# Rebalancing of LayerNorm sums and first-block normalisation scaling across the Vector, Pool, Scalar and Tensor engines, with a finer final output store

A Trainium2 kernel in raw Bass for eight cores, reviewed for correctness before it was run.

## The reference

~~~python
import numpy as np
import jax
import jax.numpy as jnp
def _softmax(x, axis=-1):
    return jax.nn.softmax(x, axis=axis)
def _gelu(x):
    return jax.nn.gelu(x, approximate=True)
def _silu(x):
    return jax.nn.silu(x)
def _sigmoid(x):
    return jax.nn.sigmoid(x)
def _layernorm(x, axis=-1, eps=1e-5):
    m = jnp.mean(x, axis=axis, keepdims=True)
    v = jnp.var(x, axis=axis, keepdims=True)
    return (x - m) / jnp.sqrt(v + eps)
def _scatter_add(tgt, idx, src, axis=0):
    return tgt.at[idx].add(src)
def _segment_sum(src, seg, n):
    return jax.ops.segment_sum(src, seg, n)
kernel_name = 'mk_seq_preln_d1_jaxref_1024_ffd16d'
def setup_inputs(seed: int = 0):
    np.random.seed(seed)
    _w = jnp.asarray
    def _L0_attn_setup():
        import jax, jax.numpy as jnp
        import numpy as np
        HEADS = 16
        key = jax.random.key(seed)
        k1, k2, k3 = jax.random.split(key, 3)
        B, N, C = (4, 4096, 1024)
        x = jax.random.normal(k1, (B, N, C), dtype=jnp.float32)
        w_qkv = jax.random.normal(k2, (3 * C, C), dtype=jnp.float32) * C ** (-0.5)
        w_proj = jax.random.normal(k3, (C, C), dtype=jnp.float32) * C ** (-0.5)
        b_proj = jnp.zeros((C,), dtype=jnp.float32)
        return {'x': x, 'w_qkv': w_qkv, 'w_proj': w_proj, 'b_proj': b_proj}
    _L0_attn_in = _L0_attn_setup()
    def _L0_ffn_setup():
        import jax, jax.numpy as jnp
        import numpy as np
        B, S, D = (4, 2048, 1024)
        N_EXPERTS, EXPERT_SIZE = (16, 256)
        WIDTH = N_EXPERTS * EXPERT_SIZE
        key = jax.random.key(seed)
        k_x, k_w1, k_w2, k_g = jax.random.split(key, 4)
        x = jax.random.normal(k_x, (B, S, D), dtype=jnp.float32)
        w1 = jax.random.normal(k_w1, (D, WIDTH), dtype=jnp.float32) / np.sqrt(D).astype(np.float32)
        b1 = jnp.zeros((WIDTH,), dtype=jnp.float32)
        w2 = jax.random.normal(k_w2, (WIDTH, D), dtype=jnp.float32) / np.sqrt(WIDTH).astype(np.float32)
        b2 = jnp.zeros((D,), dtype=jnp.float32)
        return {'x': x, 'w1': w1, 'b1': b1, 'w2': w2, 'b2': b2}
    _L0_ffn_in = _L0_ffn_setup()
    _d = {
        "L0_attn_x": _L0_attn_in["x"],
        "L0_attn_w_qkv": _L0_attn_in["w_qkv"],
        "L0_attn_w_proj": _L0_attn_in["w_proj"],
        "L0_attn_b_proj": _L0_attn_in["b_proj"],
        "L0_ffn_w1": _L0_ffn_in["w1"],
        "L0_ffn_b1": _L0_ffn_in["b1"],
        "L0_ffn_w2": _L0_ffn_in["w2"],
        "L0_ffn_b2": _L0_ffn_in["b2"],
    }
    _x0 = _d["L0_attn_x"]
    _d["L0_attn_x"] = jax.random.normal(jax.random.fold_in(jax.random.key(seed), 1), (8, 4096, 1024), dtype=_x0.dtype)
    del _x0
    return _d
def reference(L0_attn_x, L0_attn_w_qkv, L0_attn_w_proj, L0_attn_b_proj, L0_ffn_w1, L0_ffn_b1, L0_ffn_w2, L0_ffn_b2):
    def _L0_attn_ref(x, w_qkv, w_proj, b_proj):
        import jax, jax.numpy as jnp
        import numpy as np
        HEADS = 16
        B, N, C = x.shape
        H = HEADS
        D = C // H
        qkv = x @ w_qkv.T
        q, k, v = jnp.split(qkv, 3, axis=-1)
        def to_bhdn(t):
            return t.reshape(B, N, H, D).transpose(0, 2, 3, 1)
        q = jax.nn.relu(to_bhdn(q))
        k = jax.nn.relu(to_bhdn(k))
        v = to_bhdn(v)
        eps = jnp.finfo(q.dtype).eps
        ksum = k.sum(axis=-1)
        z = 1.0 / (jnp.einsum('bhd,bhdn->bhn', ksum, q) + eps)
        context = jnp.einsum('bhdn,bhen->bhde', v, k)
        out = jnp.einsum('bhde,bhen->bhdn', context, q)
        out = out * z[:, :, None, :]
        out = out.transpose(0, 3, 1, 2).reshape(B, N, C)
        return out @ w_proj.T + b_proj
    def _L0_ffn_ref(x, w1, b1, w2, b2):
        import jax, jax.numpy as jnp
        import numpy as np
        B, S, D = (4, 2048, 1024)
        N_EXPERTS, EXPERT_SIZE = (16, 256)
        WIDTH = N_EXPERTS * EXPERT_SIZE
        h = jax.nn.relu(jnp.einsum('bsd,dw->bsw', x, w1) + b1)
        return jnp.einsum('bsw,wd->bsd', h, w2) + b2
    x = L0_attn_x
    x = x + _L0_attn_ref(_layernorm(x, axis=-1), L0_attn_w_qkv, L0_attn_w_proj, L0_attn_b_proj)
    x = x + _L0_ffn_ref(_layernorm(x, axis=-1), L0_ffn_w1, L0_ffn_b1, L0_ffn_w2, L0_ffn_b2)
    return x
~~~

## The kernel before

This version passed the check below.

Parts that the change does not touch are left out, as marked.

~~~python
import numpy as np
from contextlib import ExitStack
import concourse.bass as bass
import concourse.mybir as mybir
from concourse.bass_utils import run_bass_kernel_spmd
F32 = mybir.dt.float32
BF16 = mybir.dt.bfloat16
AF = mybir.ActivationFunctionType
ALU = mybir.AluOpType
B = 8
N = 4096
C = 1024
CK = C // 128
W = 4096
WK = W // 128
NB = 512
NBLK = N // NB
NSUB = NB // 128
NT = N // 128
NQ = 4
QW = WK // NQ
EPS_LN = 1e-5
EPS_Z = float(np.finfo(np.float32).eps)
KB = 1024
# ... lines 25 to 32 left out
def gkv(i, s, jt):
    if i == 0:
        return 16 + 4 * jt + s
    if i == 1:
        return 32 + 4 * s + jt
    if i < 5:
        return 24 * i + 8 + 4 * s + jt
    return (124, 141, 158)[i - 5] + 4 * s + jt
def gbank(g):
    return g % 8 if g < 16 else g % 4
def gfree(g):
    return g - 7 if g < 20 else g - 3
def fold_by_vector(f):
    return f % 4 == 3
def evicted_by_vector(f):
    return (f + 1) // 4
def evicted_by_scalar(f):
    return f + 1 - (f + 1) // 4
def scaled_by_vector(b, c):
    return b == 0 and c in (3, 6)
def scaled_by_pool(b, c):
    return sum(not scaled_by_vector(0, k) for k in range(c + 1)) if b == 0 else 8 * b + c - 1
NG = 192
NPRE = 2
def build_nc():
    nc = bass.Bass("TRN2", target_bir_lowering=False)
    xb_h = nc.dram_tensor("xb", [NBLK, 128, CK, NB], F32, kind="ExternalInput")
    wq_h = nc.dram_tensor("wq", [128, CK, C], F32, kind="ExternalInput")
    wkv_h = nc.dram_tensor("wkv", [4, 128, CK, 512], F32, kind="ExternalInput")
    wp_h = nc.dram_tensor("wp", [128, CK, C], F32, kind="ExternalInput")
    bprojc_h = nc.dram_tensor("bprojc", [128, CK], F32, kind="ExternalInput")
    w1_h = nc.dram_tensor("w1", [8, 128, CK, 512], F32, kind="ExternalInput")
    b1c_h = nc.dram_tensor("b1c", [128, WK], F32, kind="ExternalInput")
    w2_h = nc.dram_tensor("w2", [NQ, 128, QW, C], F32, kind="ExternalInput")
    b2c_h = nc.dram_tensor("b2c", [128, CK], F32, kind="ExternalInput")
    outb_h = nc.dram_tensor("outb", [NBLK, 128, CK, NB], F32, kind="ExternalOutput")
    qsc = nc.dram_tensor("qsc", [NBLK, 128, CK, NB], BF16, kind="Internal")
# ... lines 70 to 78 left out
    with st:
        def S(name):
            return st.enter_context(nc.semaphore(name))
# ... lines 82 to 85 left out
        O_WK = 64 * KB
        O_WV = 80 * KB
        O_WP = 96 * KB
        O_WQ = 112 * KB
        O_KV = 128 * KB
        O_XA = 144 * KB
        O_L0 = 160 * KB
        O_L1 = 168 * KB
        O_QO = 176 * KB
        O_T = 184 * KB
        O_KA = 200 * KB
        O_D = 204 * KB
        O_SQ = 206 * KB
        O_C = 207 * KB
# ... lines 100 to 118 left out
        var = AT("var", [128, NB], F32, O_T + 10 * KB)
        rstd = AT("rstd", [128, NB], F32, O_T + 12 * KB)
        tmp = [AT("tmp0", [128, NB], F32, O_T + 14 * KB), AT("tmp1", [128, NB], F32, O_D)]
        x0f = AT("x0f", [128, CK, NB], F32, O_W1)
        xc0 = AT("xc0", [128, CK, NB], BF16, O_W1 + 16 * KB)
        sqp = AT("sqp", [128, NPRE, CK, NB], BF16, O_W1 + 24 * KB)
        tmpp = AT("tmpp", [128, 3, NB], F32, O_W1 + 40 * KB)
        nm0 = AT("nm0", [128, NB], F32, O_W1 + 46 * KB)
        x1f = AT("x1f", [128, CK, NB], F32, O_W1 + 48 * KB)
        kacc = AT("kacc", [128, C], F32, O_KA)
        khl = AT("khl", [128, 2, C], BF16, O_T + 8 * KB)
        ctxbd = AT("ctxbd", [128, CK, 128], BF16, O_T + 12 * KB)
        w2_sb = [AT("w2_0", [128, QW, C], BF16, O_WK), AT("w2_1", [128, QW, C], BF16, O_WV),
                 AT("w2_2", [128, QW, C], BF16, O_WP), AT("w2_3", [128, QW, C], BF16, O_WQ)]
        m_raw = AT("m_raw", [128, CK, C], BF16, O_WK)
        m_sb = AT("m_sb", [128, CK, C], BF16, O_KV)
        x1 = [AT("x1a", [128, CK, NB], F32, O_XA), AT("x1b", [128, CK, NB], F32, O_L1)]
        h = AT("h", [128, QW, NB], BF16, O_L0)
        qz = AT("qz", [128, CK, NB], BF16, O_T)
        hl2 = AT("hl2", [128, 4, NB], BF16, O_T)
        tmp2 = AT("tmp2", [128, 2, NB], F32, O_T + 4 * KB)
        ln2 = AT("ln2", [128, CK, NB], BF16, O_T + 8 * KB)
        dsum = AT("dsum", [128, NB], F32, O_KA)
        zt = AT("zt", [128, NB], F32, O_KA + 2 * KB)
        dhl = AT("dhl", [128, 2, NB], BF16, O_D)
        sumx2 = AT("sumx2", [128, NB], F32, O_KA)
        sums2 = AT("sums2", [128, NB], F32, O_KA + 2 * KB)
        var2 = AT("var2", [128, NB], F32, O_KA)
        rstd2 = AT("rstd2", [128, NB], F32, O_KA + 2 * KB)
        sq2 = AT("sq2", [128, NB], BF16, O_SQ)
        onesA = AT("onesA", [128, 128], BF16, O_C)
        bprojc = AT("bprojc_sb", [128, CK], F32, O_C + 256)
        b1c = AT("b1c_sb", [128, WK], F32, O_C + 288)
        b2c = AT("b2c_sb", [128, CK], F32, O_C + 416)
        epsA = AT("epsA", [128, 1], F32, O_C + 448)
# ... lines 154 to 157 left out
        PB = [st.enter_context(nc.psum_tensor(f"PB{k}", [128, 512], F32)) for k in range(8)]
        PSX = PB[6]
        PSS = PB[7]
# ... lines 161 to 220 left out
        s_pm = S("s_pm")
        s_pmv = S("s_pmv")
        s_lnx2 = S("s_lnx2")
        s_mmf1 = S("s_mmf1")
        s_hev = S("s_hev")
        s_mmf2 = S("s_mmf2")
        s_oev = S("s_oev")
        s_ost = [S("s_ost0"), S("s_ost1")]
        s_dve = S("s_dve")
        s_act = S("s_act")
        n_dve = [0]
        n_act = [0]
        def dve_then(inst):
            inst.then_inc(s_dve, 1)
            n_dve[0] += 1
            nc.vector.wait_ge(s_dve, n_dve[0])
        def act_then(inst):
            inst.then_inc(s_act, 1)
            n_act[0] += 1
            nc.scalar.wait_ge(s_act, n_act[0])
        def tensor_program():
            T = nc.tensor
            def stats_tile(i, c):
                if i >= 1:
                    T.wait_ge(s_rown, i)
                T.wait_ge(s_cast, 8 * i + c + 1)
                T.matmul(PSX[:, :], onesA[:, :], xc0[:, c, :] if i == 0 else xa[:, 1, c, :],
                         start=(c == 0), stop=(c == CK - 1))
                T.wait_ge(s_sqp, 8 * i + c + 1)
                mm = T.matmul(PSS[:, :], onesA[:, :], sqp[:, i, c, :],
                              start=(c == 0), stop=(c == CK - 1))
                if c == CK - 1:
                    mm.then_inc(s_mmst, 1)
            def stats(i):
                T.wait_ge(s_shl, i - NPRE + 1)
                if i == NPRE:
                    T.wait_ge(s_gev, 16)
                T.wait_ge(s_lnx, 8 * i)
                T.matmul(PSX[:, :], onesA[:, :], hl[:, 0, :], start=True, stop=False)
                T.matmul(PSX[:, :], onesA[:, :], hl[:, 1, :], start=False, stop=True)
                T.matmul(PSS[:, :], onesA[:, :], hl[:, 2, :], start=True, stop=False)
                T.matmul(PSS[:, :], onesA[:, :], hl[:, 3, :],
# ... lines 263 to 279 left out
            def qproj(i, j):
# ... lines 281 to 289 left out
                mm.then_inc(s_mmg, 1)
            def kvproj(i, s, first, last):
                if s == 0 and first == 0:
                    T.wait_ge(s_lnx, 8 * i + 8)
# ... lines 294 to 314 left out
            def ksums():
                T.wait_ge(s_khl, 1)
                T.wait_ge(s_lnx, 8 * NBLK)
                for j in range(CK):
                    for k in range(2):
# ... lines 320 to 362 left out
            def stats2(b):
                T.wait_ge(s_shl2, b + 1)
                if b >= 1:
                    T.wait_ge(s_lnx2, 8 * b)
                T.matmul(PSX[:, :], onesA[:, :], hl2[:, 0, :], start=True, stop=False)
                T.matmul(PSX[:, :], onesA[:, :], hl2[:, 1, :], start=False, stop=True)
                T.matmul(PSS[:, :], onesA[:, :], hl2[:, 2, :], start=True, stop=False)
                T.matmul(PSS[:, :], onesA[:, :], hl2[:, 3, :],
                         start=False, stop=True).then_inc(s_mmst2, 1)
            def ffn1_first():
                T.wait_ge(s_w1, 16 * 8)
                for c in range(CK):
                    T.wait_ge(s_lnx2, c + 1)
                    for w in range(4):
                        if c == 0:
# ... lines 378 to 382 left out
            def ffn1(b, k, wl):
# ... lines 384 to 389 left out
                for c in range(CK):
                    if w == 0:
                        T.wait_ge(s_lnx2, 8 * b + c + 1)
                    mm = T.matmul(PB[n % 2][:, :], w1_sb[:, w // 4, c, (w % 4) * 128:(w % 4 + 1) * 128],
                                  ln2[:, c, :], start=(c == 0), stop=(c == CK - 1))
                mm.then_inc(s_mmf1, 1)
            def ffn2(b, k, d):
# ... lines 397 to 399 left out
                if m >= 2:
                    T.wait_ge(s_oev, m - 1)
                for wl in range(QW):
                    if d == 0:
                        T.wait_ge(s_hev, WK * b + QW * k + wl + 1)
                    mm = T.matmul(PB[2 + m % 2][:, :],
                                  w2_sb[k][:, wl, d * 128:(d + 1) * 128], h[:, wl, :],
# ... lines 407 to 417 left out
            for jt in range(4):
                for s in range(NSUB):
                    kvproj(0, s, jt, jt + 1)
                    if jt == 3 and s >= 1:
                        context(s - 1)
            for s in range(NSUB):
                kvproj(1, s, 0, 2)
                if s == 1:
                    stats(2)
                kvproj(1, s, 2, 4)
                context(NSUB + s - 1)
            for i in range(NPRE, NBLK):
                if i < 5:
                    for j in range(CK):
                        qproj(i, j)
                elif i == 5:
                    for j in range(4):
                        qproj(5, j)
                else:
                    qproj(5, i - 2)
                for s in range(NSUB):
                    kvproj(i, s, 0, 3)
                    if i in (5, 6) and s == 1:
                        stats(i + 1)
                    kvproj(i, s, 3, 4)
                    context(NSUB * i + s - 1)
                    if i < 5 and s == 0:
                        stats(i + 1)
            qproj(7, 0)
            context(NT - 1)
            ksums()
            qproj(7, 1)
            for r in range(4):
                for f in range(4 * r, 4 * r + 4):
                    fold(f)
                qproj(7, 2 + r)
# ... lines 454 to 466 left out
            for b in range(NBLK):
                nxt = b + 1
                for k in range(NQ):
                    for wl in range(QW):
# ... lines 471 to 474 left out
                        else:
                            ffn1(b, k, wl)
                    if k == 2 and nxt < NBLK:
                        proj(nxt)
                    for d in range(CK):
                        ffn2(b, k, d)
                        if k == 1 and nxt < NBLK and d == 4:
                            den(nxt)
                        if k == 2 and nxt < NBLK and d == 4:
                            stats2(nxt)
        def scalar_program():
            A = nc.scalar
            def square_direct(i, c):
                if i == 0:
                    A.wait_ge(s_x0[c], 16)
                    A.activation(sqp[:, 0, c, :], x0f[:, c, :], AF.Square).then_inc(s_sqp, 1)
                else:
                    A.wait_ge(s_x1f[c], 16)
                    A.activation(sqp[:, 1, c, :], x1f[:, c, :], AF.Square).then_inc(s_sqp, 1)
            def square(i, c):
                n = 8 * (i - NPRE) + c
                if c == 0:
                    A.wait_ge(s_xa[i % 2], 16 * (i // 2))
                if n >= 2:
                    A.wait_ge(s_sadd, n - 1)
                A.activation(xsq[:, n % 2, :], xa[:, i % 2, c, :], AF.Square).then_inc(s_sqp, 1)
            def rows(i):
                A.wait_ge(s_mmst, i + 1)
                if i >= 1:
                    A.wait_ge(s_lnx, 8 * i)
                A.activation(var[:, :], PSX[:, :], AF.Square, scale=1.0 / C).then_inc(s_msq, 1)
                A.wait_ge(s_rowv, i + 1)
                act_then(A.activation(var[:, :], var[:, :], AF.Ln, bias=epsA[:, 0:1]))
                A.activation(rstd[:, :], var[:, :], AF.Exp, scale=-0.5).then_inc(s_rstd, 1)
            def evict_q(i, j):
                g = gq(i, j)
                hf = j // 4
                A.wait_ge(s_mmg, g + 1)
                if i == 1:
                    if j == 0:
                        A.wait_ge(s_lnx, 8)
                    dst = qpre[:, hf, j % 4, :]
                elif 2 * i + hf >= 13:
                    if (i, j) == (7, 0):
                        A.wait_ge(s_mmg, gkv(7, 3, 3) + 1)
                    dst = qlate[:, 2 * i + hf - 13, j % 4, :]
                else:
                    if i >= 2 and j % 4 == 0:
                        A.wait_ge(s_qst[hf], 16 * (i - 1))
                    dst = qout[:, hf, j % 4, :]
                A.activation(dst, PB[gbank(g)][:, :], AF.Relu).then_inc(s_gev, 1)
# ... lines 526 to 551 left out
            def zrecip(b):
# ... lines 553 to 555 left out
                else:
                    A.wait_ge(s_lnx2, 8 * b)
                A.activation(zt[:, :], PB[4][:, :], AF.Ln, bias=epsZ[:, 0:1]).then_inc(s_zln, 1)
                A.wait_ge(s_zln, b + 1)
                A.activation(zt[:, :], zt[:, :], AF.Exp, scale=-1.0).then_inc(s_z, 1)
            def square2(b, j):
                A.wait_ge(s_x1, 8 * b + j + 1)
                if 8 * b + j >= 1:
                    A.wait_ge(s_sadd2, 8 * b + j)
                A.activation(sq2[:, :], x1[b % 2][:, j, :], AF.Square).then_inc(s_sq2, 1)
            def rows2(b):
                A.wait_ge(s_mmst2, b + 1)
                A.activation(var2[:, :], PSX[:, :], AF.Square, scale=1.0 / C).then_inc(s_msq2, 1)
                A.wait_ge(s_rowv2, b + 1)
                act_then(A.activation(var2[:, :], var2[:, :], AF.Ln, bias=epsA[:, 0:1]))
                A.activation(rstd2[:, :], var2[:, :], AF.Exp, scale=-0.5).then_inc(s_rstd2, 1)
            def evict_h(b, k, wl):
                n = WK * b + QW * k + wl
                A.wait_ge(s_mmf1, n + 1)
                if wl == 0 and n >= QW:
                    A.wait_ge(s_mmf2, WK * b + QW * k)
                bank = n if n < 4 else n % 2
                A.activation(h[:, wl, :], PB[bank][:, :], AF.Relu,
                             bias=b1c[:, QW * k + wl:QW * k + wl + 1]).then_inc(s_hev, 1)
            A.wait_ge(s_ones, 1)
            A.activation(warm[:, :], epsA[:, :], AF.Ln)
# ... lines 582 to 604 left out
            for i in range(NPRE, NBLK):
# ... lines 606 to 618 left out
                for s in range(NSUB):
                    for jt in range(4):
# ... lines 621 to 623 left out
                        if i == 5 and s == 3:
                            if jt < 2:
                                square(7, jt)
                            elif jt == 2:
                                square(7, 2)
                            else:
                                square(7, 3)
                                square(7, 4)
                        if i == 6 and s == 0 and jt == 0:
                            square(7, 7)
                        if i in (5, 6) and s == 1 and jt == 2:
                            rows(i + 1)
                    if i < 5 and s == 0:
                        rows(i + 1)
            evict_q(7, 0)
            context_out()
            evict_q(7, 1)
            for r in range(4):
                for f in range(4 * r, 4 * r + 4):
                    if not fold_by_vector(f):
                        evict_fold(f)
                evict_q(7, 2 + r)
# ... lines 646 to 659 left out
            for b in range(NBLK):
                nxt = b + 1
                for k in range(NQ):
                    for wl in range(QW):
                        evict_h(b, k, wl)
                    if k == 1 and nxt < NBLK:
                        zrecip(nxt)
                    if k == 2 and nxt < NBLK:
                        for j in range(CK):
                            square2(nxt, j)
                        rows2(nxt)
        def vector_program():
            V = nc.vector
            def cast(i, c):
                if i == 0:
                    V.wait_ge(s_x0[c], 16)
                    V.tensor_copy(xc0[:, c, :], x0f[:, c, :]).then_inc(s_cast, 1)
                else:
                    V.wait_ge(s_x1f[c], 16)
                    V.tensor_copy(xa[:, 1, c, :], x1f[:, c, :]).then_inc(s_cast, 1)
            def sums_of(i):
                n = i - NPRE
                V.wait_ge(s_xa[i % 2], 16 * (i // 2))
                for c in range(CK):
                    if c == 0:
                        V.wait_ge(s_sqp, 8 * i + 1)
                        V.tensor_copy(sums[:, :], xsq[:, 0, :]).then_inc(s_sadd, 1)
                        continue
                    if i >= 6:
                        pass
                    elif c == 1:
                        V.tensor_tensor(sumx[:, :], xa[:, i % 2, 0, :], xa[:, i % 2, 1, :],
                                        ALU.add).then_inc(s_xadd, 1)
                    else:
                        V.wait_ge(s_xadd, 7 * n + c - 1)
                        V.tensor_tensor(sumx[:, :], sumx[:, :], xa[:, i % 2, c, :],
                                        ALU.add).then_inc(s_xadd, 1)
                    V.wait_ge(s_sqp, 8 * i + c + 1)
                    V.wait_ge(s_sadd, 8 * n + c)
                    V.tensor_tensor(sums[:, :], sums[:, :], xsq[:, c % 2, :],
                                    ALU.add).then_inc(s_sadd, 1)
                V.wait_ge(s_xadd, 7 * n + 7)
                V.wait_ge(s_sadd, 8 * n + 8)
                V.wait_ge(s_mmst, i)
                V.tensor_copy(hl[:, 0, :], sumx[:, :])
                dve_then(V.tensor_copy(hl[:, 2, :], sums[:, :]))
                V.tensor_tensor(hl[:, 1, :], sumx[:, :], hl[:, 0, :], ALU.subtract)
                V.tensor_tensor(hl[:, 3, :], sums[:, :], hl[:, 2, :],
                                ALU.subtract).then_inc(s_shl, 1)
            def rows(i):
                V.wait_ge(s_msq, i + 1)
                V.scalar_tensor_tensor(var[:, :], PSS[:, :], 1.0 / C, var[:, :],
                                       ALU.mult, ALU.subtract).then_inc(s_rowv, 1)
                V.wait_ge(s_rstd, i + 1)
                V.scalar_tensor_tensor(nm0[:, :] if i < NPRE else PSX[:, :], PSX[:, :], -1.0 / C,
                                       rstd[:, :], ALU.mult, ALU.mult).then_inc(s_rown, 1)
            def scale_direct(i, c):
# ... lines 717 to 720 left out
            def shift_direct(i, c):
                V.wait_ge(s_pa1, 8 * i + c + 1)
                V.tensor_tensor(lnx[i][:, c, :], tmpp[:, c % 3, :], nm0[:, :],
                                ALU.add).then_inc(s_lnx, 1)
            def apply_direct(i):
                scale_direct(i, 0)
# ... lines 727 to 737 left out
            def apply(i):
# ... lines 739 to 741 left out
                for c in range(CK):
# ... lines 743 to 745 left out
                    V.tensor_tensor(lnx[i][:, c, :], tmp[c % 2][:, :], PSX[:, :],
                                    ALU.add).then_inc(s_lnx, 1)
            def ksum_split():
                V.wait_ge(s_lnx, 8 * NBLK)
                V.memset(ctxbd[:, :, :], 0.0)
                V.wait_ge(s_kacc, NT)
# ... lines 752 to 756 left out
            def ksum_out():
                V.wait_ge(s_mmD, 1)
                V.tensor_copy(kperm[:, :], PSX[:, 0:CK]).then_inc(s_D, 1)
            def evict_fold(f):
                V.wait_ge(s_mmfold, f + 1)
                V.tensor_copy(m_raw[:, f // 2, (f % 2) * 512:(f % 2 + 1) * 512],
                              PB[4 + f % 4][:, :]).then_inc(s_mevd, 1)
            def den_sum(b, j):
# ... lines 765 to 770 left out
                else:
                    V.wait_ge(s_dsum, 8 * b + j)
                    V.scalar_tensor_tensor(dsum[:, :], qz[:, j, :], kperm[:, j:j + 1], dsum[:, :],
                                           ALU.mult, ALU.add).then_inc(s_dsum, 1)
            def den_split(b):
                V.wait_ge(s_dsum, 8 * b + 8)
# ... lines 777 to 780 left out
            def qscale(b, p):
                if p == 0:
                    V.wait_ge(s_z, b + 1)
                V.tensor_tensor(qz[:, p, :], qz[:, p, :], zt[:, :], ALU.mult).then_inc(s_qz, 1)
            def sadd2(b, j):
                V.wait_ge(s_sq2, 8 * b + j + 1)
                if j == 0:
                    V.tensor_copy(sums2[:, :], sq2[:, :]).then_inc(s_sadd2, 1)
                else:
                    V.wait_ge(s_sadd2, 8 * b + j)
                    V.tensor_tensor(sums2[:, :], sums2[:, :], sq2[:, :],
                                    ALU.add).then_inc(s_sadd2, 1)
            def residual(b):
                xb = x1[b % 2]
                V.wait_ge(s_xb[b % 2], 16 * (b // 2 + 1))
                V.wait_ge(s_qz, 8 * b + 8)
                for j in range(CK):
                    if b == 0 and j >= 4 and j % 2 == 0:
                        V.wait_ge(s_xb_hi[j // 2 - 2], 16)
                    V.wait_ge(s_mmproj, 8 * b + j + 1)
                    V.scalar_tensor_tensor(xb[:, j, :], PB[4 + j % 2][:, :], bprojc[:, j:j + 1],
                                           xb[:, j, :], ALU.add, ALU.add).then_inc(s_x1, 1)
                    if j >= 1:
                        sadd2(b, j - 1)
                sadd2(b, CK - 1)
            def split_hi(b):
                V.wait_ge(s_xadd2, 7 * b + 7)
                V.wait_ge(s_sadd2, 8 * b + 8)
                V.tensor_copy(hl2[:, 0, :], sumx2[:, :])
                V.tensor_copy(hl2[:, 2, :], sums2[:, :]).then_inc(s_hi2, 1)
            def split_lo(b):
                V.wait_ge(s_hi2, b + 1)
                V.tensor_tensor(hl2[:, 1, :], sumx2[:, :], hl2[:, 0, :], ALU.subtract)
                V.tensor_tensor(hl2[:, 3, :], sums2[:, :], hl2[:, 2, :],
                                ALU.subtract).then_inc(s_shl2, 1)
            def row_var2(b):
                V.wait_ge(s_msq2, b + 1)
                V.scalar_tensor_tensor(var2[:, :], PSS[:, :], 1.0 / C, var2[:, :],
                                       ALU.mult, ALU.subtract).then_inc(s_rowv2, 1)
            def row_shift2(b):
                V.wait_ge(s_rstd2, b + 1)
                V.scalar_tensor_tensor(PSX[:, :], PSX[:, :], -1.0 / C, rstd2[:, :],
                                       ALU.mult, ALU.mult).then_inc(s_rown2, 1)
            def scale2(c):
                V.wait_ge(s_lnx2, c - 1)
                V.tensor_tensor(tmp2[:, c % 2, :], x1[0][:, c, :], rstd2[:, :],
                                ALU.mult).then_inc(s_pmv, 1)
            def shift2(b, c):
                if scaled_by_vector(b, c):
                    V.wait_ge(s_pmv, 1 if c == 3 else 2)
                else:
                    V.wait_ge(s_pm, scaled_by_pool(b, c))
                if c == 0:
                    V.wait_ge(s_rown2, b + 1)
                    if b >= 1:
                        V.wait_ge(s_mmf1, WK * b)
                V.tensor_tensor(ln2[:, c, :], tmp2[:, c % 2, :], PSX[:, :],
                                ALU.add).then_inc(s_lnx2, 1)
            def output(b, k, d):
                m = WK * b + QW * k + d
                xb = x1[b % 2]
                V.wait_ge(s_mmf2, m + 1)
                if k == 0:
                    V.scalar_tensor_tensor(xb[:, d, :], PB[2 + m % 2][:, :], b2c[:, d:d + 1],
                                           xb[:, d, :], ALU.add, ALU.add).then_inc(s_oev, 1)
                else:
                    V.wait_ge(s_oev, m - 7)
                    V.tensor_tensor(xb[:, d, :], xb[:, d, :], PB[2 + m % 2][:, :],
                                    ALU.add).then_inc(s_oev, 1)
            V.memset(onesA[:, :], 1.0)
            V.memset(bones[:, :], 0.0)
            V.memset(epsZ[:, :], EPS_Z)
            V.memset(epsA[:, :], EPS_LN).then_inc(s_ones, 1)
            for c in range(CK):
                cast(0, c)
            rows(0)
            apply_direct(0)
            rows(1)
            apply_direct(1)
            for i in range(NPRE, NBLK):
                sums_of(i)
                rows(i)
                apply(i)
            ksum_split()
            ksum_out()
            for r in range(4):
                den_sum(0, 2 * r)
                den_sum(0, 2 * r + 1)
                if r == 3:
                    den_split(0)
                evict_fold(4 * r + 3)
            for p in range(CK):
                qscale(0, p)
            V.wait_ge(s_cst, 48)
            residual(0)
            split_hi(0)
            split_lo(0)
            row_var2(0)
            row_shift2(0)
            for c in range(CK):
                if scaled_by_vector(0, c + 1):
                    scale2(c + 1)
                shift2(0, c)
            for b in range(NBLK):
                nxt = b + 1
                for k in range(NQ):
                    if nxt < NBLK:
                        if k == 1:
                            for j in range(CK):
                                den_sum(nxt, j)
                            den_split(nxt)
                        if k == 2:
                            for p in range(CK):
                                qscale(nxt, p)
                            residual(nxt)
                        if k == 3:
                            shift2(nxt, 0)
                            shift2(nxt, 1)
                    for d in range(CK):
                        output(b, k, d)
                        if nxt < NBLK:
                            if k == 2 and d == 0:
                                split_hi(nxt)
                            if k == 2 and d == 1:
                                split_lo(nxt)
                            if k == 2 and d == 4:
                                row_var2(nxt)
                            if k == 2 and d == 5:
                                row_shift2(nxt)
                            if k == 3 and d + 2 < CK:
                                shift2(nxt, d + 2)
        def gpsimd_program():
            G = nc.gpsimd
# ... lines 914 to 920 left out
            def ksum(n):
                i, s = n // NSUB, n % NSUB
                G.wait_ge(s_gev, gkv(i, s, 1) + 1)
                if n == 0:
                    G.tensor_copy(kacc[:, :], kt[:, s, :]).then_inc(s_kacc, 1)
                else:
                    G.wait_ge(s_kacc, n)
                    G.tensor_tensor(kacc[:, :], kacc[:, :], kt[:, s, :],
                                    ALU.add).then_inc(s_kacc, 1)
            def xsum(i):
                n = i - NPRE
                G.wait_ge(s_shl, n)
                G.wait_ge(s_xa[i % 2], 16 * (i // 2))
                G.tensor_tensor(sumx[:, :], xa[:, i % 2, 0, :], xa[:, i % 2, 1, :],
                                ALU.add).then_inc(s_xadd, 1)
                for c in range(2, CK):
                    G.wait_ge(s_xadd, 7 * n + c - 1)
                    G.tensor_tensor(sumx[:, :], sumx[:, :], xa[:, i % 2, c, :],
                                    ALU.add).then_inc(s_xadd, 1)
            def xsum2(b):
                xb = x1[b % 2]
                G.wait_ge(s_qz, 8 * b + 8)
                G.wait_ge(s_x1, 8 * b + 2)
                G.tensor_tensor(sumx2[:, :], xb[:, 0, :], xb[:, 1, :],
                                ALU.add).then_inc(s_xadd2, 1)
                for j in range(2, CK):
                    G.wait_ge(s_x1, 8 * b + j + 1)
                    G.wait_ge(s_xadd2, 7 * b + j - 1)
                    G.tensor_tensor(sumx2[:, :], sumx2[:, :], xb[:, j, :],
                                    ALU.add).then_inc(s_xadd2, 1)
            def scale2(b, c):
                if scaled_by_vector(b, c):
                    return
                if c == 0:
                    G.wait_ge(s_rstd2, b + 1)
                if c < 2:
                    G.wait_ge(s_mmst2, b + 1)
                else:
                    G.wait_ge(s_lnx2, 8 * b + c - 1)
                G.tensor_tensor(tmp2[:, c % 2, :], x1[b % 2][:, c, :], rstd2[:, :],
                                ALU.mult).then_inc(s_pm, 1)
            G.dma_start(bprojc[:, :], bprojc_h.ap()).then_inc(s_cst, 16)
            G.dma_start(b1c[:, :], b1c_h.ap()).then_inc(s_cst, 16)
            G.dma_start(b2c[:, :], b2c_h.ap()).then_inc(s_cst, 16)
            G.wait_ge(s_x1f[0], 16)
            for c in range(CK):
                G.dma_start(wq_sb[:, c, :], wq_d[:, c, :]).then_inc(s_wq[c], 16)
            for jt in range(4):
                G.dma_start((wk_sb if jt < 2 else wv_sb)[:, jt % 2, :, :],
                            wkv_d[jt, :, :, :]).then_inc(s_wkv[jt], 16)
            for i in range(NBLK):
                if i + 2 < NBLK:
                    if i >= 1:
                        G.wait_ge(s_lnx, 8 * (i + 1))
                    if i == 1:
                        G.wait_ge(s_qpre[0], 16)
                        G.wait_ge(s_qpre[1], 16)
                    G.dma_start(xa[:, i % 2, :, :], xb_d[i + 2, :, :, :]).then_inc(s_xa[i % 2], 16)
                if 1 <= i < 6:
                    background(2 * i - 2)
                    background(2 * i - 1)
                if i in (5, 6):
                    xsum(i + 1)
                for s in range(NSUB):
                    ksum(NSUB * i + s)
            G.wait_ge(s_m, 16 * CK)
            G.dma_start(w2_sb[0][:, :, :], w2_d[0, :, :, :]).then_inc(s_w2[0], 16)
            G.dma_start(w2_sb[2][:, :, :], w2_d[2, :, :, :]).then_inc(s_w2[2], 16)
            xsum2(0)
            for c in range(CK):
                scale2(0, c)
            for k in range(3):
                G.wait_ge(s_qlate[k], 16)
# ... lines 994 to 996 left out
            G.dma_start(w2_sb[3][:, :, :], w2_d[3, :, :, :]).then_inc(s_w2[3], 16)
            for b in range(1, NBLK):
                xsum2(b)
                for c in range(CK):
                    scale2(b, c)
        def sync_program():
            Y = nc.sync
            def store_q(i, hf):
                Y.wait_ge(s_gev, gq(i, 4 * hf + 3) + 1)
                if i == 1:
                    src, done = qpre[:, hf, :, :], s_qpre[hf]
                elif 2 * i + hf >= 13:
                    src, done = qlate[:, 2 * i + hf - 13, :, :], s_qlate[2 * i + hf - 13]
                else:
                    src, done = qout[:, hf, :, :], s_qst[hf]
                Y.dma_start(qsc_d[i, :, 4 * hf:4 * hf + 4, :], src).then_inc(done, 16)
            def load_q(b):
                if b == 1:
                    Y.wait_ge(s_qpre[0], 16)
                    Y.wait_ge(s_qpre[1], 16)
                elif b < 6:
                    Y.wait_ge(s_qst[0], 16 * max(b, 1))
                    Y.wait_ge(s_qst[1], 16 * max(b, 1))
                elif b == 6:
                    Y.wait_ge(s_qst[0], 16 * 6)
# ... lines 1022 to 1047 left out
            store_q(5, 0)
            Y.wait_ge(s_lnx, 8 * NBLK)
            load_q(0)
            Y.dma_start(x1[0][:, 0:4, :], xb_d[0, :, 0:4, :]).then_inc(s_xb[0], 16)
            for p in range(CK):
                move_m(p)
            Y.wait_ge(s_mmg, gq(7, 7) + 1)
            for k in range(2):
                Y.dma_start(x1[0][:, 4 + 2 * k:6 + 2 * k, :],
                            xb_d[0, :, 4 + 2 * k:6 + 2 * k, :]).then_inc(s_xb_hi[k], 16)
            store_q(7, 0)
# ... lines 1059 to 1063 left out
            Y.wait_ge(s_qst[0], 16 * 6)
            Y.wait_ge(s_qst[1], 16 * 5)
            for b in range(NBLK):
                if b + 1 < NBLK:
                    Y.wait_ge(s_lnx2, 8 * (b + 1))
                    load_q(b + 1)
                if b == 0:
                    load_x(1)
                for hf in range(4):
                    Y.wait_ge(s_oev, WK * b + 3 * QW + 2 * hf + 2)
                    Y.dma_start(outb_d[b, :, 2 * hf:2 * hf + 2, :],
                                x1[b % 2][:, 2 * hf:2 * hf + 2, :]).then_inc(s_ost[b % 2], 16)
                if b + 2 < NBLK:
                    Y.wait_ge(s_ost[b % 2], 64 * (b // 2 + 1))
                    load_x(b + 2)
            Y.wait_ge(s_ost[0], 64 * NBLK // 2)
            Y.wait_ge(s_ost[1], 64 * NBLK // 2)
        tensor_program()
        scalar_program()
        vector_program()
        gpsimd_program()
        sync_program()
    return nc
_NC_CACHE = None
def kernel(L0_attn_x, L0_attn_w_qkv, L0_attn_w_proj, L0_attn_b_proj,
           L0_ffn_w1, L0_ffn_b1, L0_ffn_w2, L0_ffn_b2):
# ... lines 1090 to 1110 left out
    if _NC_CACHE is None:
        _NC_CACHE = build_nc()
# ... lines 1113 to 1124 left out
~~~

## The change

The change shortens two stretches where engines wait on each other. The row sums of blocks 6 and 7 of the first LayerNorm move to the Vector engine, and its first two squares are joined in a single add, so seven increments per block replace eight. For block 0 of the second LayerNorm, Vector scales chunks 0, 2 and 4 through its own buffer `tmp2v`, while Pool scales 1, 3, 5, 6 and 7 through `tmp2` and `tmp2p`. The statistics of blocks 6 and 7 move to other points of the projection loop, the last square-sum of each block after block 0 moves behind an output step, and the last store is split in two so that its first half leaves earlier.

~~~diff
--- before.py
+++ after.py
@@ -48,11 +48,11 @@
     return (f + 1) // 4
 def evicted_by_scalar(f):
     return f + 1 - (f + 1) // 4
 def scaled_by_vector(b, c):
-    return b == 0 and c in (3, 6)
+    return b == 0 and c in (0, 2, 4)
 def scaled_by_pool(b, c):
-    return sum(not scaled_by_vector(0, k) for k in range(c + 1)) if b == 0 else 8 * b + c - 1
+    return (0, 1, 1, 2, 2, 3, 4, 5)[c] if b == 0 else 8 * b + c - 2
 NG = 192
 NPRE = 2
 def build_nc():
     nc = bass.Bass("TRN2", target_bir_lowering=False)
@@ -135,8 +135,10 @@
         x1 = [AT("x1a", [128, CK, NB], F32, O_XA), AT("x1b", [128, CK, NB], F32, O_L1)]
         h = AT("h", [128, QW, NB], BF16, O_L0)
         qz = AT("qz", [128, CK, NB], BF16, O_T)
         hl2 = AT("hl2", [128, 4, NB], BF16, O_T)
+        tmp2v = AT("tmp2v", [128, NB], F32, O_T)
+        tmp2p = AT("tmp2p", [128, NB], F32, O_T + 2 * KB)
         tmp2 = AT("tmp2", [128, 2, NB], F32, O_T + 4 * KB)
         ln2 = AT("ln2", [128, CK, NB], BF16, O_T + 8 * KB)
         dsum = AT("dsum", [128, NB], F32, O_KA)
         zt = AT("zt", [128, NB], F32, O_KA + 2 * KB)
@@ -237,8 +239,13 @@
         def act_then(inst):
             inst.then_inc(s_act, 1)
             n_act[0] += 1
             nc.scalar.wait_ge(s_act, n_act[0])
+        def scaled(b, c):
+            if b >= 1:
+                return tmp2[:, c % 2, :]
+            return (None, tmp2[:, 0, :], None, tmp2[:, 1, :], None, tmp2p[:, :],
+                    tmp2[:, 0, :], tmp2[:, 1, :])[c]
         def tensor_program():
             T = nc.tensor
             def stats_tile(i, c):
                 if i >= 1:
@@ -435,14 +442,14 @@
                         qproj(5, j)
                 else:
                     qproj(5, i - 2)
                 for s in range(NSUB):
-                    kvproj(i, s, 0, 3)
-                    if i in (5, 6) and s == 1:
-                        stats(i + 1)
-                    kvproj(i, s, 3, 4)
+                    kvproj(i, s, 0, 2)
+                    if i == 5 and s == 1:
+                        stats(6)
+                    kvproj(i, s, 2, 4)
                     context(NSUB * i + s - 1)
-                    if i < 5 and s == 0:
+                    if i < 5 and s == 0 or i == 6 and s == 1:
                         stats(i + 1)
             qproj(7, 0)
             context(NT - 1)
             ksums()
@@ -491,14 +498,16 @@
                 else:
                     A.wait_ge(s_x1f[c], 16)
                     A.activation(sqp[:, 1, c, :], x1f[:, c, :], AF.Square).then_inc(s_sqp, 1)
             def square(i, c):
-                n = 8 * (i - NPRE) + c
+                n = i - NPRE
                 if c == 0:
                     A.wait_ge(s_xa[i % 2], 16 * (i // 2))
-                if n >= 2:
-                    A.wait_ge(s_sadd, n - 1)
-                A.activation(xsq[:, n % 2, :], xa[:, i % 2, c, :], AF.Square).then_inc(s_sqp, 1)
+                if c >= 2:
+                    A.wait_ge(s_sadd, 7 * n + max(1, c - 2))
+                elif n >= 1:
+                    A.wait_ge(s_sadd, 7 * n - 1 + c)
+                A.activation(xsq[:, c % 2, :], xa[:, i % 2, c, :], AF.Square).then_inc(s_sqp, 1)
             def rows(i):
                 A.wait_ge(s_mmst, i + 1)
                 if i >= 1:
                     A.wait_ge(s_lnx, 8 * i)
@@ -630,11 +639,11 @@
                                 square(7, 3)
                                 square(7, 4)
                         if i == 6 and s == 0 and jt == 0:
                             square(7, 7)
-                        if i in (5, 6) and s == 1 and jt == 2:
-                            rows(i + 1)
-                    if i < 5 and s == 0:
+                        if i == 5 and s == 1 and jt == 1:
+                            rows(6)
+                    if i < 5 and s == 0 or i == 6 and s == 1:
                         rows(i + 1)
             evict_q(7, 0)
             context_out()
             evict_q(7, 1)
@@ -679,28 +688,25 @@
                     V.tensor_copy(xa[:, 1, c, :], x1f[:, c, :]).then_inc(s_cast, 1)
             def sums_of(i):
                 n = i - NPRE
                 V.wait_ge(s_xa[i % 2], 16 * (i // 2))
-                for c in range(CK):
-                    if c == 0:
-                        V.wait_ge(s_sqp, 8 * i + 1)
-                        V.tensor_copy(sums[:, :], xsq[:, 0, :]).then_inc(s_sadd, 1)
-                        continue
-                    if i >= 6:
-                        pass
-                    elif c == 1:
+                for c in range(1, CK):
+                    if c == 1:
                         V.tensor_tensor(sumx[:, :], xa[:, i % 2, 0, :], xa[:, i % 2, 1, :],
                                         ALU.add).then_inc(s_xadd, 1)
-                    else:
-                        V.wait_ge(s_xadd, 7 * n + c - 1)
-                        V.tensor_tensor(sumx[:, :], sumx[:, :], xa[:, i % 2, c, :],
-                                        ALU.add).then_inc(s_xadd, 1)
+                        V.wait_ge(s_sqp, 8 * i + 2)
+                        V.tensor_tensor(sums[:, :], xsq[:, 0, :], xsq[:, 1, :],
+                                        ALU.add).then_inc(s_sadd, 1)
+                        continue
+                    V.wait_ge(s_xadd, 7 * n + c - 1)
+                    V.tensor_tensor(sumx[:, :], sumx[:, :], xa[:, i % 2, c, :],
+                                    ALU.add).then_inc(s_xadd, 1)
                     V.wait_ge(s_sqp, 8 * i + c + 1)
-                    V.wait_ge(s_sadd, 8 * n + c)
+                    V.wait_ge(s_sadd, 7 * n + c - 1)
                     V.tensor_tensor(sums[:, :], sums[:, :], xsq[:, c % 2, :],
                                     ALU.add).then_inc(s_sadd, 1)
                 V.wait_ge(s_xadd, 7 * n + 7)
-                V.wait_ge(s_sadd, 8 * n + 8)
+                V.wait_ge(s_sadd, 7 * n + 7)
                 V.wait_ge(s_mmst, i)
                 V.tensor_copy(hl[:, 0, :], sumx[:, :])
                 dve_then(V.tensor_copy(hl[:, 2, :], sums[:, :]))
                 V.tensor_tensor(hl[:, 1, :], sumx[:, :], hl[:, 0, :], ALU.subtract)
@@ -801,9 +807,8 @@
                     V.scalar_tensor_tensor(xb[:, j, :], PB[4 + j % 2][:, :], bprojc[:, j:j + 1],
                                            xb[:, j, :], ALU.add, ALU.add).then_inc(s_x1, 1)
                     if j >= 1:
                         sadd2(b, j - 1)
-                sadd2(b, CK - 1)
             def split_hi(b):
                 V.wait_ge(s_xadd2, 7 * b + 7)
                 V.wait_ge(s_sadd2, 8 * b + 8)
                 V.tensor_copy(hl2[:, 0, :], sumx2[:, :])
@@ -821,22 +826,23 @@
                 V.wait_ge(s_rstd2, b + 1)
                 V.scalar_tensor_tensor(PSX[:, :], PSX[:, :], -1.0 / C, rstd2[:, :],
                                        ALU.mult, ALU.mult).then_inc(s_rown2, 1)
             def scale2(c):
-                V.wait_ge(s_lnx2, c - 1)
-                V.tensor_tensor(tmp2[:, c % 2, :], x1[0][:, c, :], rstd2[:, :],
+                V.wait_ge(s_mmst2, 1)
+                V.tensor_tensor(tmp2v[:, :], x1[0][:, c, :], rstd2[:, :],
                                 ALU.mult).then_inc(s_pmv, 1)
             def shift2(b, c):
                 if scaled_by_vector(b, c):
-                    V.wait_ge(s_pmv, 1 if c == 3 else 2)
+                    V.wait_ge(s_pmv, c // 2 + 1)
+                    src = tmp2v[:, :]
                 else:
                     V.wait_ge(s_pm, scaled_by_pool(b, c))
+                    src = scaled(b, c)
                 if c == 0:
                     V.wait_ge(s_rown2, b + 1)
                     if b >= 1:
                         V.wait_ge(s_mmf1, WK * b)
-                V.tensor_tensor(ln2[:, c, :], tmp2[:, c % 2, :], PSX[:, :],
-                                ALU.add).then_inc(s_lnx2, 1)
+                V.tensor_tensor(ln2[:, c, :], src, PSX[:, :], ALU.add).then_inc(s_lnx2, 1)
             def output(b, k, d):
                 m = WK * b + QW * k + d
                 xb = x1[b % 2]
                 V.wait_ge(s_mmf2, m + 1)
@@ -872,15 +878,16 @@
             for p in range(CK):
                 qscale(0, p)
             V.wait_ge(s_cst, 48)
             residual(0)
+            sadd2(0, CK - 1)
             split_hi(0)
             split_lo(0)
             row_var2(0)
             row_shift2(0)
             for c in range(CK):
-                if scaled_by_vector(0, c + 1):
-                    scale2(c + 1)
+                if scaled_by_vector(0, c):
+                    scale2(c)
                 shift2(0, c)
             for b in range(NBLK):
                 nxt = b + 1
                 for k in range(NQ):
@@ -899,8 +906,9 @@
                     for d in range(CK):
                         output(b, k, d)
                         if nxt < NBLK:
                             if k == 2 and d == 0:
+                                sadd2(nxt, CK - 1)
                                 split_hi(nxt)
                             if k == 2 and d == 1:
                                 split_lo(nxt)
                             if k == 2 and d == 4:
@@ -926,18 +934,8 @@
                 else:
                     G.wait_ge(s_kacc, n)
                     G.tensor_tensor(kacc[:, :], kacc[:, :], kt[:, s, :],
                                     ALU.add).then_inc(s_kacc, 1)
-            def xsum(i):
-                n = i - NPRE
-                G.wait_ge(s_shl, n)
-                G.wait_ge(s_xa[i % 2], 16 * (i // 2))
-                G.tensor_tensor(sumx[:, :], xa[:, i % 2, 0, :], xa[:, i % 2, 1, :],
-                                ALU.add).then_inc(s_xadd, 1)
-                for c in range(2, CK):
-                    G.wait_ge(s_xadd, 7 * n + c - 1)
-                    G.tensor_tensor(sumx[:, :], sumx[:, :], xa[:, i % 2, c, :],
-                                    ALU.add).then_inc(s_xadd, 1)
             def xsum2(b):
                 xb = x1[b % 2]
                 G.wait_ge(s_qz, 8 * b + 8)
                 G.wait_ge(s_x1, 8 * b + 2)
@@ -950,15 +948,17 @@
                                     ALU.add).then_inc(s_xadd2, 1)
             def scale2(b, c):
                 if scaled_by_vector(b, c):
                     return
-                if c == 0:
+                if c <= 1:
                     G.wait_ge(s_rstd2, b + 1)
-                if c < 2:
+                if c < 2 or b == 0:
                     G.wait_ge(s_mmst2, b + 1)
-                else:
+                if b == 0 and c >= 6:
+                    G.wait_ge(s_lnx2, (2, 4)[c - 6])
+                elif b >= 1 and c >= 2:
                     G.wait_ge(s_lnx2, 8 * b + c - 1)
-                G.tensor_tensor(tmp2[:, c % 2, :], x1[b % 2][:, c, :], rstd2[:, :],
+                G.tensor_tensor(scaled(b, c), x1[b % 2][:, c, :], rstd2[:, :],
                                 ALU.mult).then_inc(s_pm, 1)
             G.dma_start(bprojc[:, :], bprojc_h.ap()).then_inc(s_cst, 16)
             G.dma_start(b1c[:, :], b1c_h.ap()).then_inc(s_cst, 16)
             G.dma_start(b2c[:, :], b2c_h.ap()).then_inc(s_cst, 16)
@@ -978,10 +978,8 @@
                     G.dma_start(xa[:, i % 2, :, :], xb_d[i + 2, :, :, :]).then_inc(s_xa[i % 2], 16)
                 if 1 <= i < 6:
                     background(2 * i - 2)
                     background(2 * i - 1)
-                if i in (5, 6):
-                    xsum(i + 1)
                 for s in range(NSUB):
                     ksum(NSUB * i + s)
             G.wait_ge(s_m, 16 * CK)
             G.dma_start(w2_sb[0][:, :, :], w2_d[0, :, :, :]).then_inc(s_w2[0], 16)
@@ -1069,16 +1067,22 @@
                     load_q(b + 1)
                 if b == 0:
                     load_x(1)
                 for hf in range(4):
+                    if b == NBLK - 1 and hf == 3:
+                        for d in (6, 7):
+                            Y.wait_ge(s_oev, WK * b + 3 * QW + d + 1)
+                            Y.dma_start(outb_d[b, :, d, :],
+                                        x1[b % 2][:, d, :]).then_inc(s_ost[b % 2], 16)
+                        continue
                     Y.wait_ge(s_oev, WK * b + 3 * QW + 2 * hf + 2)
                     Y.dma_start(outb_d[b, :, 2 * hf:2 * hf + 2, :],
                                 x1[b % 2][:, 2 * hf:2 * hf + 2, :]).then_inc(s_ost[b % 2], 16)
                 if b + 2 < NBLK:
                     Y.wait_ge(s_ost[b % 2], 64 * (b // 2 + 1))
                     load_x(b + 2)
             Y.wait_ge(s_ost[0], 64 * NBLK // 2)
-            Y.wait_ge(s_ost[1], 64 * NBLK // 2)
+            Y.wait_ge(s_ost[1], 64 * NBLK // 2 + 16)
         tensor_program()
         scalar_program()
         vector_program()
         gpsimd_program()
~~~

## The check

The check is the build for the chip, then a run in the instruction-level simulator with its race detector on. The run must end, and the outputs must be finite and agree with the reference within bounds. The ways it can end:

A. it passes
B. a data race: two accesses to the same memory (SBUF, PSUM or DRAM) that nothing orders, a PSUM bank conflict among them
C. a semaphore race: a wait that different increments can meet, or an increment or clear that is not ordered with a wait and can change what the wait sees
D. deadlock or hang: instructions wait on each other for ever, whether the build finds the cycle, the simulator stops, or the run times out
E. NaN or inf turns up in an output or on the way
F. wrong values: finite, but they differ from the reference by more than the check allows
G. a read of memory that was never written or still holds another tile's data, or an access out of bounds
H. the build refuses the kernel: no space, an operand or instruction that the hardware rules do not allow, or a check of the builder such as low-precision accumulation
I. the chip stops the program with an error

## The review, before the run

**`tmp2v`, block 0 (least trusted).** One 2 KiB buffer serves chunks 0, 2 and 4. Vector's order is:
- `scale2(0)`, wait `s_pmv>=1`, `shift2(0,0)` reads `tmp2v`;
- wait `s_pm>=1`, `shift2(0,1)`;
- `scale2(2)` overwrites `tmp2v`.

The only wait in `scale2` is now `V.wait_ge(s_mmst2, 1)`, which was met long before. The wait on `s_pm` is fed by Pool's chunk 1, which depends on `s_rstd2` and `s_mmst2` only. So no wait shows that `shift2(0,0)` has finished reading when `scale2(2)` writes. The same holds for `shift2(0,2)` against `scale2(4)`, since Pool's chunk 3 does not depend on `s_lnx2`.

The removed line `V.wait_ge(s_lnx2, c - 1)` would have given 1 for c=2 and 3 for c=4, exactly the needed counts. Write after write is covered by the `s_pmv` waits; write after read is not.

Elsewhere the file guards such reuse even on one engine. `ksum_split` has Vector wait on its own `s_lnx` before the memset over `tmp0`, and `residual` waits on its own `s_qz`. In-order streaming makes wrong values unlikely. The open question is whether the detector accepts Vector program order for write after read.

**`tmp2v`/`tmp2p` over `hl2`.** They cover O_T to O_T+4K, which is `hl2`. Both writers wait for `s_mmst2>=1`, after the matmuls that read `hl2`. `load_q(1)` waits for `s_lnx2>=8`. Safe.

**Pool slots, block 0.** Chunk 6 reuses `tmp2[0]` after `s_lnx2>=2` (shift 1 done). Chunk 7 reuses `tmp2[1]` after `s_lnx2>=4` (shift 3 done). Safe.

**`s_pm`, `s_pmv`.** Pool makes five increments in block 0: chunks 1, 3, 5, 6, 7 give 1 to 5, matching the tuple. For b>=1, 5+8(b-1)+c+1 = 8b+c-2. Vector's `c // 2 + 1` gives 1, 2, 3. Correct.

**`s_sadd`, `xsq`.** Vector increments seven times per block, reaching 7n+c. For c>=2 the slot was last read at 7n+max(1,c-2). For c=0 and 1 the earlier block's readers are 7n-1 and 7n. All match `square`. Square 2 needs the add of squares 0 and 1, both earlier on Scalar, so no cycle.

**`s_xadd`, `sumx`.** Vector alone now increments, seven per block. Overwriting `sumx` follows the chain `s_shl`, statistics matmuls, `s_msq`, which Vector awaited in `rows(i-1)`. `xa` loads still wait for `s_lnx`.

**Moved statistics.** For block 6, Tensor runs `stats(6)` after jt 0–1 of (5, s=1), and Scalar runs `rows(6)` after jt=1. For block 7 both follow s=1 of i=6. The orders agree. `stats` still waits for `s_shl` and `s_lnx >= 8*i` before rewriting PSX and PSS. The hidden squares of block 6 must precede `rows(6)`; that leaves a small deadlock risk.

**Deferred `sadd2(nxt, 7)`.** Scalar's square 7 needs `s_sadd2 >= 8*nxt+7`, supplied inside `residual`. `split_hi` still follows the eighth add. `output(b,2,0)` needs only the projection and ffn2 work already queued. No cycle.

**Final store.** `s_ost[1]` receives four blocks of 64 plus one extra DMA, 272 in all, matching `64 * NBLK // 2 + 16`. Chunks 6 and 7 wait for their own `s_oev` counts. Safe.

**Operands and numerics.** All new operands start at partition 0, with one PSUM input at most. `sums` stays F32 and the sum is unchanged apart from the fused first step.

Chances: A 41%, B 49%, C 2%, D 4%, E 0.5%, F 1.5%, G 1%, H 1%, I 0%.

Forecast: B.

## The result

The version failed with a data race.

~~~text
RaceCondition: Single-core race (core 0)
WRITE(tmp2v_85) without proper synchronization with prior op READ(tmp2v_85) which is DVE instruction #322, but this WRITE is only synchronized with DVE instructions through #321.
Prior Instruction I-10191 : DVE TensorTensor out=[dt.bfloat16@ln2_88_set:[[4096, 128], [1, 512]]] in=[dt.float32@tmp2v_85_set:[[512, 128], [1, 512]], dt.float32@PB6_set:[[512, 128], [1, 512]]] op=AluOpType.add  update:S[s_lnx2]++1
Current Instruction I-10195 : DVE TensorTensor out=[dt.float32@tmp2v_85_set:[[512, 128], [1, 512]]] in=[dt.float32@x1a_80_set+1024:[[4096, 128], [1, 512]], dt.float32@rstd2_95_set:[[512, 128], [1, 512]]] op=AluOpType.mult  update:S[s_pmv]++1
~~~

## The repair

A later version passed the same check. Against the failing version:

~~~diff
--- before.py
+++ after.py
@@ -821,19 +821,22 @@
             def row_var2(b):
                 V.wait_ge(s_msq2, b + 1)
                 V.scalar_tensor_tensor(var2[:, :], PSS[:, :], 1.0 / C, var2[:, :],
                                        ALU.mult, ALU.subtract).then_inc(s_rowv2, 1)
             def row_shift2(b):
                 V.wait_ge(s_rstd2, b + 1)
                 V.scalar_tensor_tensor(PSX[:, :], PSX[:, :], -1.0 / C, rstd2[:, :],
                                        ALU.mult, ALU.mult).then_inc(s_rown2, 1)
             def scale2(c):
-                V.wait_ge(s_mmst2, 1)
+                if c == 0:
+                    V.wait_ge(s_mmst2, 1)
+                else:
+                    V.wait_ge(s_lnx2, c - 1)
                 V.tensor_tensor(tmp2v[:, :], x1[0][:, c, :], rstd2[:, :],
                                 ALU.mult).then_inc(s_pmv, 1)
             def shift2(b, c):
                 if scaled_by_vector(b, c):
                     V.wait_ge(s_pmv, c // 2 + 1)
                     src = tmp2v[:, :]
                 else:
                     V.wait_ge(s_pm, scaled_by_pool(b, c))
                     src = scaled(b, c)
~~~

## Why

The fault lies in Vector's `scale2` for block 0, where one buffer, `tmp2v`, now serves chunks 0, 2 and 4. The changed body waits only on `V.wait_ge(s_mmst2, 1)`, and then writes `tmp2v[:, :]`.

The Vector loop runs `scale2(c)` for c in (0, 2, 4) just before `shift2(0, c)`. Its code order at the start is:

1. `scale2(0)` writes `tmp2v` and raises `s_pmv` to 1.
2. `shift2(0, 0)` waits for `s_pmv` at 1 and for `s_rown2`. It reads `tmp2v` and PSX, writes `ln2` chunk 0, and raises `s_lnx2` to 1.
3. `shift2(0, 1)` waits for `s_pm` at 1, reads `tmp2[:, 0, :]`, and raises `s_lnx2` to 2.
4. `scale2(2)` waits for `s_mmst2` at 1, which was met earlier, and overwrites `tmp2v`.

No wait between steps 2 and 4 shows that step 2 has completed. `s_pm` at 1 comes from Pool's chunk 1, which waits on `s_rstd2` and `s_mmst2`. Both lie upstream of `shift2(0, 0)`. The wait on `s_pmv` shows that `scale2(0)` finished, so the two writes are ordered. The read between them is not.

The message names this pair. The prior instruction writes `ln2` at offset 0, reads `tmp2v` and `PB6` (PSX), and increments `s_lnx2`, so it is `shift2(0, 0)`. The current one reads `x1a` at offset 1024, which is two chunks of 512, and increments `s_pmv`, so it is `scale2(2)`. "Only synchronized with DVE instructions through #321" fits `scale2(0)`, the operation just before the read and the one `s_pmv` confirms. That numbering is inferred.

The same gap stood between `shift2(0, 2)` and `scale2(4)`. The printed message does not mention that pair.

The version before the change had `V.wait_ge(s_lnx2, c - 1)` in `scale2`. There it held back a Vector write to a `tmp2` slot until Vector's own earlier read of that slot was complete. The change dropped this line although the new buffer is reused in the same way.

The repair brings that line back for c other than 0:
- For c=2 the wait is `s_lnx2 >= 1`, reached only when `shift2(0, 0)` completes.
- For c=4 the wait is `s_lnx2 >= 3`, reached only when `shift2(0, 2)` completes.

These are exactly the previous readers, so this is a real ordering and not a way of hiding the access. It adds no deadlock, because each awaited increment comes from an instruction earlier in Vector's own queue.

The `if c == 0` branch keeps the `s_mmst2` wait for the first write, which covers the bytes of `hl2`. Later chunks no longer need to repeat it, since Vector has already passed it. Dropping it there is not part of the cure.

The rest of the diff is context. The other parts of the change passed the check unaltered, among them the seven-step square sums, the moved statistics, the Pool slots, the delayed `sadd2` and the split store.

The evidence does not show whether the failing version would have computed wrong values. It also does not show the check's verdict on the c=4 pair taken alone.

## On a chip

Harm on a chip is unlikely but not excluded. The Trainium skill page "VectorE: DVE Perf Modes" measures stale data only for a same-engine read after write with no semaphore, and there one intervening Vector op removed it; here `shift2(0, 1)` stands between the read and the overwrite. That page does not measure a write after a read between two Vector instructions, so the judgement is inference from the page and the code order, not a run.

## The review in hindsight

The review was right, and its deciding step was to list Vector's order around `tmp2v` and ask which wait proves the read complete. It separated "Write after write is covered by the `s_pmv` waits; write after read is not." It also worked out that the removed `s_lnx2` line would have given 1 and 3, the same counts the repair uses.

One supporting example names the wrong buffer. The review says the memset in `ksum_split` lies over `tmp0`. `ctxbd` holds 8 × 128 BF16 values, 2 KiB per partition, at `O_T + 12 * KB`, which is where `rstd` lies; `tmp0` starts at `O_T + 14 * KB`. The point survives, because Vector's `rows` reads `rstd` before that wait.

The review left whether program order suffices as an open question and put 41% on a pass. The removed line itself was strong evidence: in the passing version it made Vector wait on a counter that only Vector raises, before Vector reused a slot that Vector had read.

## What to carry to other kernels

When a scratch buffer is moved or renamed, redo every reuse: for each overwrite, name every reader of the old contents and find the wait or explicit drain that proves each one complete, even when reader and writer share one engine. A wait on the previous write's own increment says nothing about the read that came after it. In this run the race detector did not accept Vector's program order as protection for a write after a read. When a change deletes an engine's wait on its own counter, ask which reuse it guarded and whether the new code still reuses memory in that way.
